# A change to a kernel

A Trainium2 kernel in raw Bass. Each change is traced through the code before it is run; then its result is given, and at the end why.

## The kernel

This version passes the check below. Parts that the changes do not touch are left out, as marked.

~~~python
from contextlib import ExitStack
import concourse.bass as bass
from concourse import mybir
F32 = mybir.dt.float32
BF16 = mybir.dt.bfloat16
I32 = mybir.dt.int32
U8 = mybir.dt.uint8
ALU = mybir.AluOpType
ACT = mybir.ActivationFunctionType
AX = mybir.AxisListType
P = 128
def bass_xattn_moe_twice(nc, x, ctx_in, bias, attn_mask, mask, pad_mask,
                         w0, b0, w_router, wi, wo, w1, b1, gate_w, gate_b, expert_w, expert_b, out):
    B, S, D = x.shape
    H, J = bias.shape[1], bias.shape[3]
    DK = D // H
    NE, _, F = wi.shape
    NG = gate_w.shape[0]
    CAP = 64
    NT = S // P
    FC = F // P
    HJ = H * J
    NC = -(-HJ // P)
    HJP = NC * P
# ... lines 25 to 35 left out
    MASKED = -1e30
    LAYERS = 2
    ROUTE0, ROUTE1 = 18, 24
    ctx = ExitStack()
    with ctx:
        def sb(name, shape, dt=F32):
            return ctx.enter_context(nc.sbuf_tensor(name, shape, dt))
# ... lines 43 to 46 left out
        X = sb("X", [P, B, NT, D])
        ident = sb("ident", [P, P])
# ... lines 49 to 57 left out
        W = sb("W", [P, 8, D])
        WT = sb("WT", [P, 8, D])
# ... lines 60 to 63 left out
        ctxR = sb("ctxR", [P, HJP])
# ... lines 65 to 73 left out
        BI = [sb(f"BI{g}", [P, H, 2, J]) for g in range(2)]
        MI = [sb(f"MI{g}", [P, 2, J], I32) for g in range(2)]
        MN = [sb(f"MN{g}", [P, 2, J], BF16) for g in range(2)]
# ... lines 77 to 84 left out
        a_st = sb("a_st", [P, NT, 6])
        a_mv = sb("a_mv", [P, NT, 2])
        a_ve = sb("a_ve", [P, NT])
        a_rs = sb("a_rs", [P, NT])
        a_xn = sb("a_xn", [P, NT, D])
        a_xT = sb("a_xT", [P, S])
        qT = sb("qT", [P, S])
        xr = sb("xr", [P, NT, D])
# ... lines 93 to 100 stand in the diff
        f_rs = sb("f_rs", [P, NT])
        f_xn = sb("f_xn", [P, NT, D])
        f_xT = sb("f_xT", [P, S])
        xh = sb("xh", [P, NT, D], BF16)
        xm = sb("xm", [P, NT, D], BF16)
        xl = sb("xl", [P, NT, D], BF16)
        r_m = sb("r_m", [P, NT])
# ... lines 108 to 117 left out
        r_c = sb("r_c", [P, NT, 2, NE])
        prio = sb("prio", [P, NT, NE])
        Dm = sb("Dm", [P, NT, NE, CAP], BF16)
# ... lines 121 to 127 stand in the diff
        acc = sb("acc", [P, NT, D])
        xres = acc
        bvb = a_xn[:, 0:LAYERS, :]
        SP3 = bank("SP3", [P, 3, 512])
        TB = [bank(f"TB{n}", [P, 512]) for n in range(2)]
        MB = bank("MB", [P, 512])
        HBK = bank("HBK", [P, 512])
        EBK = bank("EBK", [P, 512])
# ... lines 136 to 144 left out
        def static_first(run):
            return isinstance(run, int) and run == 0
        def wait_alone(eng, *waits):
            held = [(q, v if isinstance(v, int) else eng.to_reg(v)) for q, v in waits]
            eng.wait_ge(s["c_idn"], 1)
            for q, v in held:
                eng.wait_ge(q, v)
        def sl(t, run):
            return t[:, bass.ds(run, 1)]
# ... lines 154 to 196 left out
        def _(pool):
# ... lines 198 to 243 left out
            def rstd(aggr, mv, ve, rs, okv, okr, run):
                wait_alone(pool, (s[aggr], NT * (run + 1)))
                g.tensor_scalar(ve[:], mv[:, :, 1], EPS, None, ALU.add).then_inc(s[okv], 1)
                pool.wait_ge(s[okv], run + 1)
                g.tensor_tensor(rs[:], ve[:], half[:], ALU.pow).then_inc(s[okr], 1)
            def a_rstd(a):
                rstd("a_aggr", a_mv, a_ve, a_rs, "a_veps", "a_rstd", a)
            def f_rstd(f):
                rstd("f_aggr", f_mv, f_ve, f_rs, "f_veps", "f_rstd", f)
            def residual_bias(a, layer):
                if layer == 0:
                    pool.wait_ge(s["ld_x"], 16 * B)
# ... lines 256 to 273 stand in the diff
                                headmask[:].unsqueeze(2).broadcast_to([P, H, J]), ALU.mult).then_inc(s["k_kb1"], 1)
            def take_values(a):
                if static_first(a):
                    pool.wait_ge(s["k_vb"], 2 * B)
                else:
                    pool.wait_ge(s["pv"], NT * a)
                g.tensor_tensor(vals[:], sl(VB, a).rearrange("p o k (h d) -> p (o k) h d", h=HQ), rowmask[:],
                                ALU.mult).then_inc(s["a_vals"], 1)
            def shift(a, i):
                pool.wait_ge(s["rowmax"], NT * a + i + 1)
                S3 = SC[i % 2][:, 0:HJ].rearrange("p (h j) -> p h j", h=H)
                g.tensor_tensor(S3, S3, mx[i % 2][:].unsqueeze(2).broadcast_to([P, H, J]), ALU.subtract)\
                    .then_inc(s["shifted"], 1)
            def mask_attn(a):
                b = a - B
                if not static_first(b):
                    pool.wait_ge(s["added"], 2 * NT * a)
                g.tensor_tensor(amp[:], am[:], sl(padn, b).broadcast_to([P, NT, J]), ALU.add)\
                    .then_inc(s["ampok"], 1)
            def split_x(f):
                wait_alone(pool, (s["f_xnok"], NT * (f + 1)), *([] if static_first(f) else [(s["m_disp"], 2 * f)]))
                base = 4 * f
                g.tensor_copy(xh[:], f_xn[:]).then_inc(s["m_split"], 1)
                pool.wait_ge(s["m_split"], base + 1)
                g.tensor_tensor(xres[:], f_xn[:], xh[:], ALU.subtract).then_inc(s["m_split"], 1)
                wait_alone(pool, (s["m_split"], base + 2))
                g.tensor_copy(xm[:], xres[:]).then_inc(s["m_split"], 1)
                pool.wait_ge(s["m_split"], base + 3)
                g.tensor_tensor(xl[:], xres[:], xm[:], ALU.subtract).then_inc(s["m_split"], 1)
            def combine_weights(f, i):
                if static_first(f) and i == 0:
                    pool.wait_ge(s["k_v"], B)
                pool.wait_ge(s["m_D"], 2 * f + i // 2 + 1)
                if i >= 2 or not static_first(f):
                    pool.wait_ge(s["m_CT"], NT * f + i - 1)
# ... lines 309 to 353 stand in the diff
            act.wait_ge(s["k_ctxT"], 1)
            sc.copy(ctxT[:].rearrange("p b j -> p (b j)"), MB[:, 0:B * J]).then_inc(s["k_ctxTs"], 1)
            for n in range(2):
                act.wait_ge(s["k_w"], n + 1)
                sc.copy(WT[:, 4 * n:4 * n + 4, :].rearrange("p n d -> p (n d)"), [HBK, EBK][n][:])\
# ... lines 359 to 372 left out
            def softmax_exp(a, i):
                act.wait_ge(s["shifted"], NT * a + i + 1)
                sc.activation(SC[i % 2][:, 0:HJ], SC[i % 2][:, 0:HJ], ACT.Exp).then_inc(s["probs"], 1)
            def copy_PT(a, i):
                t = NT * a + i
                for n, (c0, c1) in enumerate(((0, 4), (4, 8), (8, NC))):
                    act.wait_ge(s["trE"], 3 * t + n + 1)
                    if n == 0 and not static_first(a if i == 0 else 1):
                        act.wait_ge(s["pv"], t)
                    sc.copy(PT[:, c0:c1, :].rearrange("p c t -> p (c t)"),
                            TB[n % 2][:, 0:(c1 - c0) * P]).then_inc(s["PTs"], 1)
            def route_exp(route, per, k, ok, ne, run):
                act.wait_ge(s[route], per * run + k)
                sc.activation(r_e[:, :, 0:ne], r_l[:, :, 0:ne], ACT.Exp).then_inc(s[ok], 1)
            def copy_ein(f, g):
# ... lines 388 to 400 stand in the diff
                sc.copy(eo[:, k].rearrange("p g d -> p (g d)"), EBK[:, 0:2 * D]).then_inc(s["m_eos"], 1)
# ... lines 402 to 462 stand in the diff
            pe.wait_ge(s["c_idn"], 1)
            pe.wait_ge(s["ld_ctx"], 16)
            for b in range(B):
                last = te.transpose(MB[:, b * J:(b + 1) * J], ctxn[:, b, :], ident[0:J, 0:J])
            last.then_inc(s["k_ctxT"], 1)
            pe.wait_ge(s["ld_w"], 16 * 8)
            for n in range(8):
                last = te.transpose([HBK, EBK][n // 4][:, (n % 4) * D:(n % 4 + 1) * D], W[:, n, :], ident[:])
# ... lines 471 to 483 left out
            def values(b):
# ... lines 485 to 490 left out
                for c in range(NC):
# ... lines 492 to 494 left out
                    last = te.matmul(o, ctxR[:, c * P:(c + 1) * P],
                                     wv[:, :, 32 * q0:32 * (q0 + len(ks))].rearrange("p l (k x) -> p l k x", x=32),
                                     start=True, stop=True)
                last.then_inc(s["k_v"], 1)
            values(0)
            with pe.Fori(1, B) as b:
# ... lines 501 to 503 left out
            pe.wait_ge(s["k_idb"], 1)
            def a_xTr(a):
# ... lines 506 to 512 stand in the diff
                pe.wait_ge(s["a_xTs"], a + 1)
                te.matmul(MB[:], WT[:, 4 * layer, :], a_xT[:], start=True, stop=True).then_inc(s["a_qok"], 1)
            def attn_scores(a, i, layer):
                t = NT * a + i
                g, r = i // 2, i % 2
                if i == 0:
                    pe.wait_ge(s["a_qTs"], a + 1)
# ... lines 520 to 524 left out
                for n, (h0, h1) in enumerate(BANKS):
# ... lines 526 to 529 left out
                    if layer == 0:
                        last = te.matmul(SP3[:, n, 0:(h1 - h0) * J], identb[:],
# ... lines 532 to 535 left out
            def turn_probs(a, i, n, c0, c1):
# ... lines 537 to 539 left out
                if n == 0 and not static_first(a if i == 0 else 1):
                    pe.wait_ge(s["PTs"], 3 * t)
                if n == 2:
                    pe.wait_ge(s["PTs"], 3 * t + 1)
                for c in range(c0, c1):
# ... lines 545 to 556 stand in the diff
                            q, c = BLOCKS[k]
                            mine = [j for j in range(NB) if BLOCKS[j][0] == q]
                            w = (vals, rowmask)[m][:, k].rearrange("p h d -> p (h d)")
                            last = te.matmul(MB[32 * q:32 * (q + 1), m * P:(m + 1) * P], w, PT[:, c, :],
                                             start=(k == mine[0]), stop=(k == mine[-1]))
# ... lines 562 to 578 stand in the diff
                pe.wait_ge(s["f_xTs"], f + 1)
                if static_first(f):
                    pe.wait_ge(s["ld_moe"], 48)
                for i in range(NT):
                    last = te.matmul(MB[:, i * NE:(i + 1) * NE], f_xT[:, i * P:(i + 1) * P], wr_s[:],
                                     start=True, stop=True)
                last.then_inc(s["m_logits"], 1)
# ... lines 586 to 596 stand in the diff
                        te.matmul(o, second[:], oh[:, t1].rearrange("p k e -> p (k e)"),
                                  start=False, stop=False, skip_group_check=True)
                        te.matmul(o[:, NE:], ones[:], oh[:, t0, 0, :], start=False, stop=False,
                                  skip_group_check=True)
                        last = te.matmul(o[:, NE:], ones[:], oh[:, t1, 0, :], start=False, stop=True,
                                         skip_group_check=True)
# ... lines 603 to 610 stand in the diff
                    for part in (xh, xm, xl):
                        last = te.matmul([HBK, EBK][g][:], part[:, i, :], Dm[:, i].rearrange("p e c -> p (e c)"),
# ... lines 613 to 629 stand in the diff
                else:
                    pe.wait_ge(s["m_hs"], NE * f + e)
                for c in range(FC):
                    last = te.matmul(HBK[:, c * P:(c + 1) * P], wi_s[:, e, c * P:(c + 1) * P],
                                     ein[:, e].rearrange("p g c -> p (g c)"), start=True, stop=True)
                last.then_inc(s["m_h"], 1)
            def down(f, k):
                pe.wait_ge(s["m_hs"], NE * f + 2 * k + 2)
                if k > 0:
                    pe.wait_ge(s["m_eos"], NE // 2 * f + k)
# ... lines 640 to 646 stand in the diff
                pe.wait_ge(s["m_eos"], NE // 2 * (f + 1))
                for i in (2 * n, 2 * n + 1):
                    for k in range(NE // 2):
                        last = te.matmul(HBK[:, i * D:(i + 1) * D], CT[:, i, k, :], eo[:, k, i // 2, :],
                                         start=(k == 0), stop=(k == NE // 2 - 1))
                if n == 1:
                    last.then_inc(s["m_comb"], 1)
            def logits1(f):
# ... lines 655 to 658 left out
                for i in range(NT):
                    last = te.matmul(MB[:, i * NG:(i + 1) * NG], f_xT[:, i * P:(i + 1) * P], gwT[:],
                                     start=True, stop=True)
                last.then_inc(s["n_logits"], 1)
            def expert_bias(f):
                m = f - B
# ... lines 665 to 670 stand in the diff
                    .then_inc(s["n_cwT"], 1)
                pe.wait_ge(s["n_cwTs"], m + 1)
                te.matmul(EBK[:], cwT[:], eb_s[:].rearrange("k i d -> k (i d)"), start=True, stop=True)\
                    .then_inc(s["n_bias"], 1)
            def experts(f, i):
                m = f - B
# ... lines 677 to 780 stand in the diff
            dve.wait_ge(s["c_ok"], 14)
            def block_kv(b):
                if static_first(b):
# ... lines 784 to 786 left out
                v.tensor_copy(ctxR[:, 0:HJ].rearrange("p (h j) -> p h j", h=H),
                              sl(ctxT, b).broadcast_to([P, H, J])).then_inc(s["k_rep"], 1)
# ... lines 789 to 806 left out
            for n in range(LAYERS):
                v.tensor_tensor(bo[:, n, :], bo[:, n, :], MB[:, n * D:(n + 1) * D], ALU.add).then_inc(s["k_bos"], 1)
            block_kv(0)
            with dve.Fori(1, B) as b:
# ... lines 811 to 842 stand in the diff
                    .then_inc(s["a_qTs"], 1)
            def softmax_max(a, i, layer):
# ... lines 845 to 847 left out
                if layer == 0 and r == 0:
                    dve.wait_ge(s[f"biasok{g}"], 32 * (a + 1))
# ... lines 850 to 853 left out
                for n, (h0, h1, k) in enumerate(((0, 2 * HB, 2), (2 * HB, H, 1))):
# ... lines 855 to 858 left out
                    i0 = SP3[:, 2 * n:2 * n + k, 0:hh * J].rearrange("p k (h j) -> p k h j", h=hh)
                    if layer == 0:
                        i1 = BI[g][:, h0:h1, r, :].rearrange("p (k h) j -> p k h j", k=k)
                    else:
                        i1 = amp[:, i:i + 1, :].unsqueeze(1).broadcast_to(shape)
                    v.tensor_tensor(o, i0, i1, ALU.add).then_inc(s["added"], 1)
                dve.wait_ge(s["added"], 2 * t + 2)
                S3 = S_[:, 0:HJ].rearrange("p (h j) -> p h j", h=H)
                v.tensor_reduce(mx[i % 2][:], S3, AX.X, ALU.max).then_inc(s["rowmax"], 1)
# ... lines 868 to 882 stand in the diff
                rk = rank[:, 0:ne].unsqueeze(1).broadcast_to(nb)
                bc = lambda z: z[:].unsqueeze(2).broadcast_to(nb)
                step(v.tensor_reduce(r_m[:], lg, AX.X, ALU.max))
                step(v.tensor_tensor(l_, lg, bc(r_m), ALU.subtract))
                dve.wait_ge(s[exp_ok], run + 1)
                step(v.tensor_reduce(r_s[:], e_, AX.X, ALU.add))
                step(v.reciprocal(r_r[:], r_s[:]))
# ... lines 890 to 905 left out
            def route0(f, st):
                dve.wait_ge(s["m_logits"], f + 1)
                top2(st, NE, oh[:, :, 0, :], oh[:, :, 1, :], 0,
# ... lines 909 to 915 stand in the diff
                    shape = [P, 2 * NE, CAP]
                    v.tensor_tensor(Dm[:, 2 * g:2 * g + 2].rearrange("p i e c -> p (i e) c"),
                                    iota1[:].unsqueeze(1).broadcast_to(shape),
                                    prio[:, 2 * g:2 * g + 2, :].rearrange("p i e -> p (i e)").unsqueeze(2)
                                    .broadcast_to(shape), ALU.is_equal).then_inc(s["m_D"], 1)
            def add_mixture(f):
                dve.wait_ge(s["m_comb"], f + 1)
                xo = sl(X, f).rearrange("p o i d -> p (o i d)")
                v.tensor_tensor(xo, xo, HBK[:], ALU.add).then_inc(s["m_out"], 1)
            def route1(f):
                m = f - B
                st = Steps("n_route", ROUTE1 * m)
# ... lines 928 to 948 left out
            def weigh_experts(f, i):
                m = f - B
                for e in range(NE):
                    n = e // 4
                    if e % 4 == 0:
                        dve.wait_ge(s["n_eo"], 2 * NT * m + 2 * i + n + 1)
                    ins = v.scalar_tensor_tensor(acc[:, i, :], [HBK, EBK][n][:, (e % 4) * D:(e % 4 + 1) * D],
                                                 cw[:, i, e:e + 1], acc[:, i, :], ALU.mult, ALU.add)
                    if e % 4 == 3:
                        ins.then_inc(s["n_used"], 1)
                        dve.wait_ge(s["n_used"], 2 * NT * m + 2 * i + n + 1)
# ... lines 960 to 1022 stand in the diff
        'L1_xattn_Wq', 'L1_xattn_bq', 'L1_xattn_Wk', 'L1_xattn_bk', 'L1_xattn_Wv', 'L1_xattn_bv',
# ... lines 1024 to 1046 left out
~~~

## The check

Each version is built for the chip and then run in the instruction-level simulator with its race detector on. The run must end, and the outputs must be finite and agree with the reference within bounds. A version can fail by a data race, a semaphore race, a deadlock, NaN or inf, wrong values, a read of memory that it has not written, or a refusal by the build. The simulator fills memory that was never written with NaN and refuses most reads of bytes that still belong to an earlier tile.

## Change 1, to the kernel above

~~~diff
--- before.py
+++ after.py
@@ -93,8 +93,7 @@
         SC = [sb(f"SC{n}", [P, HJP]) for n in range(2)]
         mx = [sb(f"mx{n}", [P, H]) for n in range(2)]
         PT = sb("PT", [P, NC, P])
-        rc = sb("rc", [P, P])
-        oT = sb("oT", [P, P])
+        rc, oT = (ctxR[:, HJP - 2 * P:HJP - P], ctxR[:, HJP - P:HJP])
         f_st = sb("f_st", [P, NT, 6])
         f_mv = sb("f_mv", [P, NT, 2])
         f_ve = sb("f_ve", [P, NT])
@@ -121,7 +120,7 @@
         Cm = ctxR[:, 0:2 * NE * CAP].rearrange("p (n e c) -> p n e c", n=2, e=NE)
         CT = sb("CT", [P, NT, NE // 2, P])
         ein = sb("ein", [P, NE, 2, CAP])
-        hT = [sb(f"hT{n}", [P, FC, 2, CAP]) for n in range(2)]
+        hT = [sb(f"hT{n}", [P, FC, 2, CAP]) for n in range(4)]
         eo = W[:].rearrange("p (k g) d -> p k g d", g=2)
         cw = sb("cw", [P, NT, NE])
         cwT = sb("cwT", [NT * NE, P])
@@ -256,18 +255,17 @@
                     if static_first(a):
                         pool.wait_ge(s["k_bos"], LAYERS)
                 else:
-                    pool.wait_ge(s["m_out"], a - B + 1)
+                    pool.wait_ge(s["m_out"], a - B + 2)
                 if not static_first(a):
                     pool.wait_ge(s["resid"], NT * a)
                 xin = sl(X, a - B * layer).rearrange("p o i d -> p (o i) d")
                 g.tensor_tensor(xr[:], xin, bo[:, layer:layer + 1, :].broadcast_to([P, NT, D]),
                                 ALU.add).then_inc(s["a_xrok"], 1)
-            def mask_out(a):
-                for gi in range(2):
-                    wait_alone(pool, (s[f"biasok{gi}"], 32 * (a + 1)),
-                               *([] if static_first(a) else [(s["scores"], 2 * NT * a)]))
-                    g.tensor_scalar(MN[gi][:], MI[gi][:], 0, MASKED, ALU.is_equal, ALU.mult)\
-                        .then_inc(s["maskn"], 1)
+            def mask_out(a, gi):
+                wait_alone(pool, (s[f"biasok{gi}"], 32 * (a + 1)),
+                           *([] if static_first(a) else [(s["scores"], 2 * NT * a)]))
+                g.tensor_scalar(MN[gi][:], MI[gi][:], 0, MASKED, ALU.is_equal, ALU.mult)\
+                    .then_inc(s["maskn"], 1)
             def block_keys(a):
                 g.tensor_tensor(sl(KB, a + B).rearrange("p o (h j) -> p (o h) j", h=H),
                                 kT[:, 1, bass.ds(a, 1), :].broadcast_to([P, H, J]),
@@ -309,45 +307,53 @@
                 g.tensor_tensor(Cm[:, i % 2], Dm[:, i],
                                 r_p[:, i, 0:NE].unsqueeze(2).broadcast_to([P, NE, CAP]),
                                 ALU.mult).then_inc(s["m_C"], 1)
-            def step(a, la, f, lf):
-                if a is not None:
+            def stretch(a, la, f, lf, m, lm):
+                A, F_ = la is not None, lf is not None
+                if A:
                     a_rstd(a)
-                if f is not None:
+                if F_:
+                    shift(f, 3)
+                if lm == 0:
+                    combine_weights(m, 2)
+                if la == 0:
+                    mask_out(a, 0)
+                if la == 1:
+                    mask_attn(a)
+                if lm == 0:
+                    combine_weights(m, 3)
+                if A:
+                    shift(a, 0)
+                if F_ and lf == 0:
+                    block_keys(f)
+                if A:
+                    take_values(a)
+                if F_:
                     f_rstd(f)
-                if a is not None:
+                if A:
                     residual_bias(a, la)
-                    if la == 0:
-                        mask_out(a)
-                    else:
-                        mask_attn(a)
-                    take_values(a)
-                    shift(a, 0)
                     shift(a, 1)
-                if f is not None and lf == 0:
+                if la == 0:
+                    mask_out(a, 1)
+                if lf == 0:
                     split_x(f)
+                if A:
+                    shift(a, 2)
+                if lf == 0:
                     combine_weights(f, 0)
                     combine_weights(f, 1)
-                if a is not None:
-                    shift(a, 2)
-                if f is not None and lf == 0:
-                    combine_weights(f, 2)
-                    combine_weights(f, 3)
-                if a is not None:
-                    shift(a, 3)
-                    if la == 0:
-                        block_keys(a)
-            step(0, 0, None, 0)
-            step(1, 0, 0, 0)
-            with pool.Fori(2, B) as a:
-                step(a, 0, a - 1, 0)
             pool.wait_ge(s["ld_am"], 32)
             g.tensor_scalar(padn[:], padb, -3e38, 2.0, ALU.mult, ALU.mult).then_inc(s["k_pad"], 1)
             pool.wait_ge(s["k_pad"], 1)
-            step(B, 1, B - 1, 0)
-            step(B + 1, 1, B, 1)
-            with pool.Fori(2, B) as n:
-                step(n + B, 1, n + B - 1, 1)
-            step(None, 1, 2 * B - 1, 1)
+            stretch(0, 0, None, None, None, None)
+            stretch(1, 0, 0, 0, None, None)
+            with pool.Fori(2, B) as a:
+                stretch(a, 0, a - 1, 0, a - 2, 0)
+            stretch(B, 1, B - 1, 0, B - 2, 0)
+            stretch(B + 1, 1, B, 1, B - 1, 0)
+            with pool.Fori(B + 2, 2 * B) as a:
+                stretch(a, 1, a - 1, 1, a - 2, 1)
+            stretch(None, None, 2 * B - 1, 1, 2 * B - 2, 1)
+            stretch(None, None, None, None, 2 * B - 1, 1)
         @block.scalar
         def _(act):
             sc = nc.scalar
@@ -388,13 +394,12 @@
                 act.wait_ge(s["m_disp"], 2 * f + g + 1)
                 sc.copy(ein[:, :, g, :], [HBK, EBK][g][:].rearrange("p (e c) -> p e c", e=NE))\
                     .then_inc(s["m_eins"], 1)
-            def copy_CT(f):
-                for i in range(NT):
-                    act.wait_ge(s["m_CT"], NT * f + i + 1)
-                    sc.copy(CT[:, i].rearrange("p k t -> p (k t)"), [HBK, EBK][i % 2][:]).then_inc(s["m_CTs"], 1)
+            def copy_CT(f, i):
+                act.wait_ge(s["m_CT"], NT * f + i + 1)
+                sc.copy(CT[:, i].rearrange("p k t -> p (k t)"), [HBK, EBK][i % 2][:]).then_inc(s["m_CTs"], 1)
             def gelu(f, e):
                 act.wait_ge(s["m_h"], NE * f + e + 1)
-                sc.activation(hT[e % 2][:].rearrange("p c g s -> p (c g s)"), HBK[:], ACT.Gelu_apprx_tanh)\
+                sc.activation(hT[e % 4][:].rearrange("p c g s -> p (c g s)"), HBK[:], ACT.Gelu_apprx_tanh)\
                     .then_inc(s["m_hs"], 1)
             def copy_eo(f, k):
                 act.wait_ge(s["m_eo"], NE // 2 * f + k + 1)
@@ -402,61 +407,68 @@
             def copy_cwT(f):
                 act.wait_ge(s["n_cwT"], f - B + 1)
                 sc.copy(cwT[:], EBK[0:NT * NE, 0:P]).then_inc(s["n_cwTs"], 1)
-            def step(a, la, f, lf, t):
-                A, M, T = a is not None, f is not None, t is not None
-                if T:
-                    gelu(t, 4)
-                    gelu(t, 5)
+            def stretch(a, la, f, lf, m, lm):
+                A, F_ = la is not None, lf is not None
                 if A:
                     a_xTcopy(a)
-                if T:
-                    gelu(t, 6)
-                    copy_eo(t, 2)
-                    gelu(t, 7)
-                    copy_eo(t, 3)
-                if M:
+                if F_:
+                    copy_PT(f, 2)
+                if lm == 0:
+                    copy_ein(m, 0)
+                    copy_ein(m, 1)
+                if F_:
+                    softmax_exp(f, 3)
+                if lm == 0:
+                    copy_CT(m, 0)
+                    copy_CT(m, 1)
+                    copy_CT(m, 2)
+                if F_:
+                    copy_PT(f, 3)
+                if lm == 0:
+                    copy_CT(m, 3)
+                    gelu(m, 0)
+                    gelu(m, 1)
+                    gelu(m, 2)
+                    copy_eo(m, 0)
+                    gelu(m, 3)
+                if A:
+                    softmax_exp(a, 0)
+                if lm == 0:
+                    copy_eo(m, 1)
+                if A:
+                    copy_PT(a, 0)
+                if F_:
                     f_xTcopy(f)
-                if A:
-                    softmax_exp(a, 0)
-                if M and lf == 0:
+                if lf == 0:
                     route_exp("m_route", ROUTE0, 2, "m_exp", NE, f)
-                if M and lf == 1:
+                if lf == 1:
                     route_exp("n_route", ROUTE1, 3, "n_exp", NG, f - B)
                 if A:
-                    copy_PT(a, 0)
                     softmax_exp(a, 1)
-                if M and lf == 1:
+                if lm == 0:
+                    gelu(m, 4)
+                    gelu(m, 5)
+                    gelu(m, 6)
+                    copy_eo(m, 2)
+                    gelu(m, 7)
+                if A:
+                    copy_PT(a, 1)
+                if lm == 0:
+                    copy_eo(m, 3)
+                if A:
+                    softmax_exp(a, 2)
+                if lf == 1:
                     copy_cwT(f)
-                if M and lf == 0:
-                    copy_ein(f, 0)
-                if A:
-                    copy_PT(a, 1)
-                if M and lf == 0:
-                    copy_ein(f, 1)
-                    copy_CT(f)
-                if A:
-                    softmax_exp(a, 2)
-                    copy_PT(a, 2)
-                    softmax_exp(a, 3)
-                if M and lf == 0:
-                    gelu(f, 0)
-                if A:
-                    copy_PT(a, 3)
-                if M and lf == 0:
-                    gelu(f, 1)
-                    gelu(f, 2)
-                    copy_eo(f, 0)
-                    gelu(f, 3)
-                    copy_eo(f, 1)
-            step(0, 0, None, 0, None)
-            step(1, 0, 0, 0, None)
+            stretch(0, 0, None, None, None, None)
+            stretch(1, 0, 0, 0, None, None)
             with act.Fori(2, B) as a:
-                step(a, 0, a - 1, 0, a - 2)
-            step(B, 1, B - 1, 0, B - 2)
-            step(B + 1, 1, B, 1, B - 1)
-            with act.Fori(2, B) as n:
-                step(n + B, 1, n + B - 1, 1, None)
-            step(None, 1, 2 * B - 1, 1, None)
+                stretch(a, 0, a - 1, 0, a - 2, 0)
+            stretch(B, 1, B - 1, 0, B - 2, 0)
+            stretch(B + 1, 1, B, 1, B - 1, 0)
+            with act.Fori(B + 2, 2 * B) as a:
+                stretch(a, 1, a - 1, 1, a - 2, 1)
+            stretch(None, None, 2 * B - 1, 1, 2 * B - 2, 1)
+            stretch(None, None, None, None, 2 * B - 1, 1)
         @block.tensor
         def _(pe):
             te = nc.tensor
@@ -506,7 +518,7 @@
                 for i in range(NT):
                     pe.wait_ge(s["a_xnok"], NT * a + i + 1)
                     if i == 0 and not static_first(a):
-                        pe.wait_ge(s["resid"], NT * a)
+                        pe.wait_ge(s["resid"], NT * a - 2)
                     last = te.transpose(MB[:, i * P:(i + 1) * P], a_xn[:, i, :], ident[:])
                 last.then_inc(s["a_xTok"], 1)
             def query(a, layer):
@@ -545,12 +557,13 @@
                     last = te.transpose(TB[n % 2][:, (c - c0) * P:(c - c0 + 1) * P],
                                         SC[i % 2][:, c * P:(c + 1) * P], ident[:])
                 last.then_inc(s["trE"], 1)
-            def weigh_values(a, i, free):
+            def weigh_values(a, i):
                 t = NT * a + i
                 if i == 0:
                     pe.wait_ge(s["a_vals"], a + 1)
+                else:
+                    pe.wait_ge(s["resid"], NT * a + i)
                 pe.wait_ge(s["PTs"], 3 * t + 3)
-                pe.wait_ge(*free)
                 for m in range(2):
                     for n, ks in enumerate(ROUNDS):
                         for k in ks:
@@ -562,17 +575,15 @@
                 last.then_inc(s["pv"], 1)
             def project(a, i, layer):
                 pe.wait_ge(s["normed"], NT * a + i + 1)
-                te.matmul(MB[:, 0:D], oT[:], WT[:, 4 * layer + 3, :], start=True, stop=True)\
+                te.matmul(MB[:, 2 * P:2 * P + D], oT, WT[:, 4 * layer + 3, :], start=True, stop=True)\
                     .then_inc(s["proj"], 1)
             def turn(a, i):
                 turn_probs(a, i, 0, 0, 4)
                 turn_probs(a, i, 1, 4, 8)
                 turn_probs(a, i, 2, 8, NC)
-            def f_xTr(f, free):
+            def f_xTr(f):
                 for i in range(NT):
                     pe.wait_ge(s["f_xnok"], NT * f + i + 1)
-                    if i == 0:
-                        pe.wait_ge(*free)
                     last = te.transpose(MB[:, i * P:(i + 1) * P], f_xn[:, i, :], ident[:])
                 last.then_inc(s["f_xTok"], 1)
             def logits0(f):
@@ -586,11 +597,11 @@
             def positions(f):
                 pe.wait_ge(s["m_route"], ROUTE0 * f + 16)
                 if not static_first(f):
-                    pe.wait_ge(s["m_eos"], NE // 2 * f)
+                    pe.wait_ge(s["m_eos"], NE // 2 * f - 1)
                 for g in range(2):
                     t0, t1 = 2 * g, 2 * g + 1
                     for i, first in ((t0, incl), (t1, incl)):
-                        o = EBK[:, i * 2 * NE:(i + 1) * 2 * NE]
+                        o = EBK[:, 2 * P + i * 2 * NE:2 * P + (i + 1) * 2 * NE]
                         second = strict if i == t0 else incl
                         te.matmul(o, first[:], oh[:, t0].rearrange("p k e -> p (k e)"),
                                   start=True, stop=False, skip_group_check=True)
@@ -603,8 +614,8 @@
                 last.then_inc(s["m_cum"], 1)
             def dispatch(f, g):
                 pe.wait_ge(s["m_split"], 4 * f + 4)
-                if g == 0 and not static_first(f):
-                    pe.wait_ge(s["m_out"], f)
+                if g == 0:
+                    pe.wait_ge(s["m_out"], f + 1)
                 pe.wait_ge(s["m_D"], 2 * f + g + 1)
                 n = 0
                 for i in (2 * g, 2 * g + 1):
@@ -613,17 +624,16 @@
                                          start=(n == 0), stop=(n == 5))
                         n += 1
                 last.then_inc(s["m_disp"], 1)
-            def turn_C(f, i0, i1):
-                for i in range(i0, i1):
-                    pe.wait_ge(s["m_C"], NT * f + i + 1)
-                    if i < 2:
-                        pe.wait_ge(s["m_eins"], 2 * f + i + 1)
-                    else:
-                        pe.wait_ge(s["m_CTs"], NT * f + i - 1)
-                    for k in range(NE // 2):
-                        last = te.transpose([HBK, EBK][i % 2][:, k * P:(k + 1) * P],
-                                            Cm[:, i % 2, 2 * k:2 * k + 2, :].rearrange("p e c -> p (e c)"), ident[:])
-                    last.then_inc(s["m_CT"], 1)
+            def turn_C(f, i):
+                pe.wait_ge(s["m_C"], NT * f + i + 1)
+                if i < 2:
+                    pe.wait_ge(s["m_eins"], 2 * f + i + 1)
+                else:
+                    pe.wait_ge(s["m_CTs"], NT * f + i - 1)
+                for k in range(NE // 2):
+                    last = te.transpose([HBK, EBK][i % 2][:, k * P:(k + 1) * P],
+                                        Cm[:, i % 2, 2 * k:2 * k + 2, :].rearrange("p e c -> p (e c)"), ident[:])
+                last.then_inc(s["m_CT"], 1)
             def up(f, e):
                 if e == 0:
                     pe.wait_ge(s["m_CTs"], NT * f + NT)
@@ -640,7 +650,7 @@
                 for g in range(2):
                     for c in range(FC):
                         for q in range(2):
-                            last = te.matmul(EBK[q * CAP:(q + 1) * CAP, g * D:(g + 1) * D], hT[q][:, c, g, :],
+                            last = te.matmul(EBK[q * CAP:(q + 1) * CAP, g * D:(g + 1) * D], hT[(2 * k + q) % 4][:, c, g, :],
                                              wo_s[:, 2 * k + q, c, :], start=(c == 0), stop=(c == FC - 1))
                 last.then_inc(s["m_eo"], 1)
             def combine(f, n):
@@ -665,6 +675,7 @@
                 pe.wait_ge(s["n_route"], ROUTE1 * (m + 1))
                 if static_first(m):
                     pe.wait_ge(s["m_eos"], NE // 2 * B)
+                    pe.wait_ge(s["m_out"], B + 1)
                 else:
                     pe.wait_ge(s["n_used"], 2 * NT * m)
                 te.transpose(EBK[0:NT * NE, 0:P], cw[:].rearrange("p i e -> p (i e)"), ident[:])\
@@ -677,104 +688,115 @@
                 for n in range(2):
                     if i == 0:
                         pe.wait_ge(s["n_acc"], m + 1)
-                        if static_first(m):
-                            pe.wait_ge(s["m_out"], B)
-                        else:
-                            pe.wait_ge(s["n_used"], 2 * NT * m)
                     else:
                         pe.wait_ge(s["n_used"], 2 * NT * m + 2 * (i - 1) + n + 1)
                     te.matmul([HBK, EBK][n][:], f_xT[:, i * P:(i + 1) * P],
                               ew_s[:, 4 * n:4 * n + 4, :].rearrange("p e d -> p (e d)"),
                               start=True, stop=True).then_inc(s["n_eo"], 1)
-            def step(a, la, f, lf, t):
-                A, M, T = a is not None, f is not None, t is not None
-                M0, M1 = M and lf == 0, M and lf == 1
-                if T:
-                    up(t, 4)
-                    up(t, 5)
-                if M:
-                    project(f, NT - 1, 0 if isinstance(f, int) and f < B or lf == 0 else 1)
+            def stretch(a, la, f, lf, m, lm):
+                A, F_ = la is not None, lf is not None
+                if F_:
+                    project(f, 1, lf)
+                    attn_scores(f, 3, lf)
                 if A:
                     a_xTr(a)
-                if T:
-                    down(t, 2)
+                if F_:
+                    turn(f, 2)
+                if lm == 0:
+                    dispatch(m, 0)
                 if A:
                     query(a, la)
-                if T:
-                    up(t, 6)
+                if lm == 0:
+                    dispatch(m, 1)
+                if lm == 1:
+                    experts(m, 0)
+                if F_:
+                    if A:
+                        pe.wait_ge(s["a_qTs"], a + 1)
+                    weigh_values(f, 2)
+                if lm == 0:
+                    turn_C(m, 0)
+                if F_:
+                    project(f, 2, lf)
                 if A:
                     attn_scores(a, 0, la)
-                if T:
-                    up(t, 7)
-                    down(t, 3)
-                if M:
-                    f_xTr(f, (s["a_qTs"], a + 1) if A else (s["resid"], NT * 2 * B))
-                if T:
-                    combine(t, 0)
-                if M0:
+                if lm == 0:
+                    turn_C(m, 1)
+                    turn_C(m, 2)
+                if lm == 1:
+                    experts(m, 1)
+                if F_:
+                    turn(f, 3)
+                if lm == 0:
+                    turn_C(m, 3)
+                    up(m, 0)
+                if lm == 1:
+                    experts(m, 2)
+                if F_:
+                    weigh_values(f, 3)
+                if lm == 0:
+                    up(m, 1)
+                    up(m, 2)
+                    down(m, 0)
+                    up(m, 3)
+                if lm == 1:
+                    experts(m, 3)
+                if F_:
+                    project(f, 3, lf)
+                if A:
+                    attn_scores(a, 1, la)
+                if lm == 0:
+                    down(m, 1)
+                if A:
+                    turn(a, 0)
+                if F_:
+                    f_xTr(f)
+                if lf == 0:
                     logits0(f)
-                if M1:
+                if lf == 1:
                     logits1(f)
-                if T:
-                    combine(t, 1)
-                if A:
-                    attn_scores(a, 1, la)
-                    turn(a, 0)
-                    weigh_values(a, 0, (s["m_route"], ROUTE0 * f + 2) if M0 else
-                                 (s["n_route"], ROUTE1 * (f - B) + 1) if M1 else (s["a_qTs"], a + 1))
-                if M0:
+                if A:
+                    if lf == 0:
+                        pe.wait_ge(s["m_route"], ROUTE0 * f + 2)
+                    if lf == 1:
+                        pe.wait_ge(s["n_route"], ROUTE1 * (f - B) + 1)
+                    weigh_values(a, 0)
+                if lm == 0:
+                    up(m, 4)
+                    up(m, 5)
+                    up(m, 6)
+                    down(m, 2)
+                if A:
+                    project(a, 0, la)
+                if lf == 0:
                     positions(f)
-                if M1:
+                if A:
+                    attn_scores(a, 2, la)
+                if lm == 0:
+                    up(m, 7)
+                if A:
+                    turn(a, 1)
+                if lm == 0:
+                    if lf == 0:
+                        pe.wait_ge(s["m_route"], ROUTE0 * f + 17)
+                    down(m, 3)
+                if A:
+                    weigh_values(a, 1)
+                if lm == 0:
+                    combine(m, 0)
+                    combine(m, 1)
+                if lf == 1:
                     expert_bias(f)
-                if A:
-                    attn_scores(a, 2, la)
-                if M0:
-                    dispatch(f, 0)
-                if M1:
-                    experts(f, 0)
-                if A:
-                    turn(a, 1)
-                    project(a, 0, la)
-                if M0:
-                    dispatch(f, 1)
-                if M1:
-                    experts(f, 1)
-                if A:
-                    weigh_values(a, 1, (s["resid"], NT * a + 1))
-                if M0:
-                    turn_C(f, 0, 4)
-                if A:
-                    attn_scores(a, 3, la)
-                    turn(a, 2)
-                    project(a, 1, la)
-                if M1:
-                    experts(f, 2)
-                if M0:
-                    up(f, 0)
-                if A:
-                    weigh_values(a, 2, (s["resid"], NT * a + 2))
-                    turn(a, 3)
-                    project(a, 2, la)
-                if M1:
-                    experts(f, 3)
-                if M0:
-                    up(f, 1)
-                    down(f, 0)
-                if A:
-                    weigh_values(a, 3, (s["resid"], NT * a + 3))
-                if M0:
-                    up(f, 2)
-                    up(f, 3)
-                    down(f, 1)
-            step(0, 0, None, 0, None)
-            step(1, 0, 0, 0, None)
+            stretch(0, 0, None, None, None, None)
+            stretch(1, 0, 0, 0, None, None)
             with pe.Fori(2, B) as a:
-                step(a, 0, a - 1, 0, a - 2)
-            step(B, 1, B - 1, 0, B - 2)
-            step(B + 1, 1, B, 1, B - 1)
-            with pe.Fori(2, B) as n:
-                step(n + B, 1, n + B - 1, 1, None)
-            step(None, 1, 2 * B - 1, 1, None)
+                stretch(a, 0, a - 1, 0, a - 2, 0)
+            stretch(B, 1, B - 1, 0, B - 2, 0)
+            stretch(B + 1, 1, B, 1, B - 1, 0)
+            with pe.Fori(B + 2, 2 * B) as a:
+                stretch(a, 1, a - 1, 1, a - 2, 1)
+            stretch(None, None, 2 * B - 1, 1, 2 * B - 2, 1)
+            stretch(None, None, None, None, 2 * B - 1, 1)
         @block.vector
         def _(dve):
             v = nc.vector
@@ -811,32 +833,41 @@
                 block_kv(b)
             dve.wait_ge(s["k_kb"], B)
             dve.wait_ge(s["k_vb"], 2 * B)
-            def layer_norm(pre, st, mv, rs, xn, run, b, freed, split=None):
-                xin = sl(X, b).rearrange("p o i d -> p (o i) d")
-                for i in range(NT):
-                    v.bn_stats(st[:, i, :], xin[:, i, :]).then_inc(s[pre + "_stats"], 1)
+            v.memset(r_m[:], 0.0).then_inc(s["m_out"], 1)
+            def x_of(run, layer):
+                return sl(X, run - B * layer).rearrange("p o i d -> p (o i) d")
+            def statistics(pre, st, mv, run, layer, i0, i1):
+                for i in range(i0, i1):
+                    v.bn_stats(st[:, i, :], x_of(run, layer)[:, i, :]).then_inc(s[pre + "_stats"], 1)
+            def aggregate(pre, st, mv, run):
                 for i in range(NT):
                     wait_alone(dve, (s[pre + "_stats"], NT * run + i + 1))
                     v.bn_aggr(mv[:, i, :], st[:, i, :]).then_inc(s[pre + "_aggr"], 1)
+            def layer_norm(pre, mv, rs, xn, run, layer):
                 if not static_first(run):
-                    dve.wait_ge(s[freed], run)
-                    if split is not None:
-                        dve.wait_ge(s["m_split"], split)
+                    dve.wait_ge(s[pre + "_xTok"], run)
+                    if pre == "f":
+                        dve.wait_ge(s["m_split"], 4 * run if layer == 0 else 4 * B)
                 dve.wait_ge(s[pre + "_rstd"], run + 1)
                 for i in range(NT):
-                    v.tensor_scalar(xn[:, i, :], xin[:, i, :], mv[:, i, 0:1], rs[:, i:i + 1],
+                    v.tensor_scalar(xn[:, i, :], x_of(run, layer)[:, i, :], mv[:, i, 0:1], rs[:, i:i + 1],
                                     ALU.subtract, ALU.mult).then_inc(s[pre + "_xnok"], 1)
+            def a_stats(a, layer):
+                if layer == 1:
+                    wait_alone(dve, (s["m_out"], a - B + 2))
+                elif static_first(a):
+                    dve.wait_ge(s["ld_x"], 16 * B)
+                statistics("a", a_st, a_mv, a, layer, 0, NT)
+                aggregate("a", a_st, a_mv, a)
             def a_norm(a, layer):
-                if layer == 0:
-                    if static_first(a):
-                        dve.wait_ge(s["ld_x"], 16 * B)
-                else:
-                    dve.wait_ge(s["m_out"], a - B + 1)
-                layer_norm("a", a_st, a_mv, a_rs, a_xn, a, a - B * layer, "a_xTok")
+                layer_norm("a", a_mv, a_rs, a_xn, a, layer)
+            def f_stats(f, layer, i0, i1):
+                wait_alone(dve, (s["resid"], NT * f + i1))
+                statistics("f", f_st, f_mv, f, layer, i0, i1)
+                if i1 == NT:
+                    aggregate("f", f_st, f_mv, f)
             def f_norm(f, layer):
-                dve.wait_ge(s["resid"], NT * (f + 1))
-                layer_norm("f", f_st, f_mv, f_rs, f_xn, f, f - B * layer, "f_xTok",
-                           4 * f if layer == 0 else 4 * B)
+                layer_norm("f", f_mv, f_rs, f_xn, f, layer)
             def scale_q(a, layer):
                 dve.wait_ge(s["a_qok"], a + 1)
                 v.tensor_scalar(qT[:], MB[:], bcol[:, 3 * layer:3 * layer + 1], SCALE, ALU.add, ALU.mult)\
@@ -868,15 +899,15 @@
             def normalise(a, i):
                 t = NT * a + i
                 dve.wait_ge(s["pv"], t + 1)
-                v.reciprocal(rc[:], MB[:, P:2 * P]).then_inc(s["recips"], 1)
+                v.reciprocal(rc, MB[:, P:2 * P]).then_inc(s["recips"], 1)
                 dve.wait_ge(s["recips"], t + 1)
-                v.tensor_tensor(oT[:], MB[:, 0:P], rc[:], ALU.mult).then_inc(s["normed"], 1)
+                v.tensor_tensor(oT, MB[:, 0:P], rc, ALU.mult).then_inc(s["normed"], 1)
             def add_residual(a, i, layer):
                 dve.wait_ge(s["proj"], NT * a + i + 1)
                 if i == 0:
                     dve.wait_ge(s["a_xrok"], a + 1)
                 xo = sl(X, a - B * layer).rearrange("p o i d -> p (o i) d")
-                v.tensor_tensor(xo[:, i, :], MB[:, 0:D], xr[:, i, :], ALU.add).then_inc(s["resid"], 1)
+                v.tensor_tensor(xo[:, i, :], MB[:, 2 * P:2 * P + D], xr[:, i, :], ALU.add).then_inc(s["resid"], 1)
             def top2(step, ne, o1, o2, k, lg, exp_ok, run):
                 nb = [P, NT, ne]
                 l_, e_, p_, p2, q_, k_ = (z[:, :, 0:ne] for z in (r_l, r_e, r_p, r_p2, r_q, r_k))
@@ -909,7 +940,7 @@
                      MB[:, 0:NT * NE].rearrange("p (i e) -> p i e", i=NT), "m_exp", f)
             def slots(f, st):
                 dve.wait_ge(s["m_cum"], f + 1)
-                st(v.tensor_tensor(r_c[:].rearrange("p i k e -> p (i k e)"), EBK[:, 0:NT * 2 * NE],
+                st(v.tensor_tensor(r_c[:].rearrange("p i k e -> p (i k e)"), EBK[:, 2 * P:2 * P + NT * 2 * NE],
                                    oh[:].rearrange("p i k e -> p (i k e)"), ALU.mult))
                 st(v.tensor_tensor(prio[:], r_c[:, :, 0, :], r_c[:, :, 1, :], ALU.add))
                 for g in range(2):
@@ -960,63 +991,69 @@
                     else:
                         ins.then_inc(s["n_sum"], 1)
                         dve.wait_ge(s["n_sum"], 6 * (NT * m + i) + 3 * n + e % 4 + 1)
-            def step(a, la, f, lf, t):
-                A, M, T = a is not None, f is not None, t is not None
-                M0, M1 = M and lf == 0, M and lf == 1
-                lp = 0 if isinstance(f, int) and f < B or lf == 0 else 1
-                if M:
-                    normalise(f, NT - 1)
+            def stretch(a, la, f, lf, m, lm):
+                A, F_ = la is not None, lf is not None
+                if A:
+                    a_stats(a, la)
+                if F_:
+                    add_residual(f, 1, lf)
+                    softmax_max(f, 3, lf)
                 if A:
                     a_norm(a, la)
-                if M:
-                    add_residual(f, NT - 1, lp)
+                if lm == 1:
+                    weigh_experts(m, 0)
+                if A:
+                    scale_q(a, la)
+                if F_:
+                    normalise(f, 2)
+                if lm == 1:
+                    weigh_experts(m, 1)
+                if F_:
+                    add_residual(f, 2, lf)
+                if A:
+                    softmax_max(a, 0, la)
+                if lm == 1:
+                    weigh_experts(m, 2)
+                if F_:
+                    normalise(f, 3)
+                if lm == 1:
+                    weigh_experts(m, 3)
+                if F_:
+                    f_stats(f, lf, 0, NT - 1)
+                    add_residual(f, 3, lf)
+                    f_stats(f, lf, NT - 1, NT)
+                if A:
+                    softmax_max(a, 1, la)
+                if F_:
                     f_norm(f, lf)
-                if A:
-                    scale_q(a, la)
-                    softmax_max(a, 0, la)
-                if M0:
+                if lf == 0:
                     st = Steps("m_route", ROUTE0 * f)
                     route0(f, st)
-                if M1:
+                if lf == 1:
                     route1(f)
-                if T:
-                    add_mixture(t)
-                if A:
-                    softmax_max(a, 1, la)
+                if A:
                     normalise(a, 0)
-                if M0:
+                    add_residual(a, 0, la)
+                if lf == 0:
                     slots(f, st)
                     assert st.n == ROUTE0
-                if M1:
+                if A:
+                    softmax_max(a, 2, la)
+                    normalise(a, 1)
+                if lm == 0:
+                    add_mixture(m)
+                if lf == 1:
                     start_acc(f)
-                if A:
-                    softmax_max(a, 2, la)
-                if M1:
-                    weigh_experts(f, 0)
-                if A:
-                    add_residual(a, 0, la)
-                    normalise(a, 1)
-                if M1:
-                    weigh_experts(f, 1)
-                if A:
-                    softmax_max(a, 3, la)
-                    add_residual(a, 1, la)
-                if M1:
-                    weigh_experts(f, 2)
-                if A:
-                    normalise(a, 2)
-                    add_residual(a, 2, la)
-                if M1:
-                    weigh_experts(f, 3)
-            step(0, 0, None, 0, None)
-            step(1, 0, 0, 0, None)
+            stretch(0, 0, None, None, None, None)
+            stretch(1, 0, 0, 0, None, None)
             with dve.Fori(2, B) as a:
-                step(a, 0, a - 1, 0, a - 2)
-            step(B, 1, B - 1, 0, B - 2)
-            step(B + 1, 1, B, 1, B - 1)
-            with dve.Fori(2, B) as n:
-                step(n + B, 1, n + B - 1, 1, None)
-            step(None, 1, 2 * B - 1, 1, None)
+                stretch(a, 0, a - 1, 0, a - 2, 0)
+            stretch(B, 1, B - 1, 0, B - 2, 0)
+            stretch(B + 1, 1, B, 1, B - 1, 0)
+            with dve.Fori(B + 2, 2 * B) as a:
+                stretch(a, 1, a - 1, 1, a - 2, 1)
+            stretch(None, None, 2 * B - 1, 1, 2 * B - 2, 1)
+            stretch(None, None, None, None, 2 * B - 1, 1)
 _INS = ['x', 'ctx_1024', 'fside_Bx16xSxS2_0', 'fside_SxS2_0', 'mask_BxSxS2_ik1', 'mask_BxS2_bf0',
         'L0_xattn_Wq', 'L0_xattn_bq', 'L0_xattn_Wk', 'L0_xattn_bk', 'L0_xattn_Wv', 'L0_xattn_bv',
         'L0_xattn_Wo', 'L0_xattn_bo', 'L0_ffn_w_router', 'L0_ffn_wi', 'L0_ffn_wo',
~~~

### Trace

1. The diff, hunk by hunk.
- `rc`, `oT` become the last two 128-column slices of `ctxR`.
- `hT` goes from 2 to 4 buffers.
- `residual_bias` waits `m_out` one higher, and `mask_out` takes one `gi`.
- Pool, ACT, PE and DVE each get a `stretch(a, la, f, lf, m, lm)` with f=a-1, m=a-2. `padn` moves ahead of the loops.
- `gelu` and `down` index `hT` mod 4; `copy_CT` and `turn_C` go per tile.
- `a_xTr` waits `resid` NT*a-2. `weigh_values` waits `resid` itself. `project` writes MB columns 256:384.
- `positions` uses EBK 256:320 and waits `m_eos` 4f-1. `dispatch` waits `m_out` f+1.
- `expert_bias` gains an `m_out` B+1 wait, and `experts` loses its i=0 waits on `m_out` and `n_used`.
- DVE gets a memset of `r_m` that increments `m_out`, and the layer norm is split into statistics and normalisation.

2. `ctxR` aliasing. `Cm` takes columns 0:2*NE*CAP = 0:1024 (8 experts, CAP 64). `rc` starts at HJP-256. Does it reach into `Cm`? The split `(8, NC)` gives NC >= 9; at NC=10, `rc` is 1024:1152 and clear, while at NC=9 it would start at 896. H and J are not printed with their values, so this stays a small residual risk. First use: DVE passes `dve.wait_ge(s["k_vb"], 2 * B)` before any `normalise`, after the matmuls that read `ctxR`. `oT` as an AP in SBUF is a legal stationary operand.

3. `m_out` counts. The memset makes 1, and `add_mixture(m)` then makes m+2. `dispatch(m,0)` waits m+1: for m=0 the memset alone meets it, for m=3 mixture 2 does, which is HBK's last reader. `residual_bias` and `a_stats` wait a-B+2, which is mixture a-B. `expert_bias` waits B+1, all B mixtures. All increments come from DVE. Stretch B needs mixture 0, produced with a=2 in an earlier stretch if B>=3; the old text also needed that.

4. MB, middle trip a=3, f=2. `a_xTr(3)` waits `resid` 10 = 4*2+2, so `add_residual(2,1)` has read MB. `query` follows `a_xTs`. PE waits `a_qTs` 4 before `weigh_values(2,2)`, so `scale_q` has read. `project(2,2)` waits `normed`, so DVE is off the bank when PE writes 256:384. `weigh_values(2,3)` waits `resid` 4*2+3 = 11. `f_xTr` dropped its explicit wait; `f_xnok` comes after `f_stats(f, lf, NT - 1, NT)`, which waits `resid` 12. `weigh_values(3,0)` waits `m_route` +2, the two logits reads. In stretch 0, `attn_scores(0,0)` has waited for `a_qTs`. MB closes.

5. EBK: can `positions(f)` meet `copy_eo` or `down(m,3)`? `positions` waits `m_eos` 4f-1 = 4m+3, so `copy_eo(m,2)` is done. `down(m,3)` writes 0:256 of the same bank, and the Trainium skill's PSUM page says different columns of one bank still collide between engines. PE first waits `m_route` ROUTE0*f+17; `positions` needs step 16, the EBK read by `r_c` is step 17 and `prio` is 18. So DVE has left the bank. Clearing bits with `start=True` harms no open group, since the position sums have ended. `dispatch(m,1)` waits `m_D` 2m+2, after that read. Closed.

6. `hT`. `gelu(m,4)` writes hT[0], read by `down(m,0)`; `up(m,4)` is issued after `down(m,0)`, and the Trainium skill's TensorE page has matmuls complete in program order, so `m_h` covers it. `gelu(m,6)` follows `down(m,1)`, and `gelu(m+1,2)` follows `down(m,3)`. `down` k=1 reads buffers 2 and 3, k=3 the same. Growth is 4 KiB less 1 KiB if FC=4; the total cannot be formed.

7. `Dm` and `r_p` now outlive their stretch: `combine_weights(m,2)` and `(m,3)` read them while DVE heads for `route0(f)`. Can DVE overwrite first? `route0(f)` waits `m_logits`; PE issues `logits0(f)` after `turn_C(m,3)`, which waits `m_C` 4m+4. Ordered. `Cm`: `combine_weights(f,0)` waits `m_CT` 4f-1 = 4m+3, so `turn_C(m,2)` has finished. `f_xT` in layer 1: `f_xTcopy(f)` follows `f_xTok`, issued after `experts(m,3)`. `cw`: `route1(f)` follows `weigh_experts(m,3)` on DVE, and `start_acc` has followed the bias matmul.

8. Deadlock walk, layer 0. Pool `combine_weights(m,2)` needs `turn_C(m,0)`, which needs `a_qTs` from DVE `scale_q(a)`, which needs `a_rstd(a)`, first in Pool. `attn_scores(a,0)` needs `mask_out(a,0)`, which needs `scores` through tile (f,3); PE does that second. `turn(f,3)` needs ACT past `copy_CT` 0..2, whose transposes come earlier in PE. `take_values(a)` needs `pv` 4a, `weigh_values(f,3)`, whose path needs only `combine_weights(m,3)` and `shift(a,0)` or earlier Pool work. `f_rstd` then meets DVE `f_norm`. `attn_scores(a,2)` needs `mask_out(a,1)`, after `shift(a,1)` on `attn_scores(a,1)`. `positions` needs `copy_eo(m,2)`, behind `gelu` 4..6 and `softmax_exp(a,1)`, all fed. `turn(a,1)` ends with `copy_PT(a,1)`, behind `gelu(m,7)`, and `up(m,7)` is earlier. `down(m,3)` needs `slots`, earlier than `normalise(a,1)`. No cycle.

9. Layer 1. `experts(m,0)` waits `n_acc` m+1; for its first m, `expert_bias` had already waited `m_out` B+1, later ones `n_used` 2*NT*m, so HBK is free. DVE `weigh_experts(m,0)` stands before `scale_q`, and PE issues `experts(m,0)` before waiting `a_qTs`. `experts(m,1)` sits after `project(f,2)` and `attn_scores(a,0)`, fed by `normalise(f,2)`, ahead of `weigh_experts(m,1)`. The last stretch (m=2B-1) has only experts. No cycle.

10. Hidden waits. The score waits on `maskn` and `k_kb1` in `attn_scores` are left out. A wait there for both masks, or for all B key blocks, would stall, since `mask_out(a,1)` and `block_keys(f)` now come after `shift(a,0)`. Likewise the early `ld_am` wait depends on the left-out load order. The local `g, r` fit per-half waits, but this cannot be settled from the printed lines.

11. Layer norm. `f_stats(f, lf, 0, NT-1)` waits `resid` NT*f+3, and `add_residual(f,2)` precedes it on DVE; the fourth tile waits 4. `bn_aggr` waits each count. `f_norm` waits `f_xTok` and `m_split` 4*run, so `f_xn` is free. `split_x(f)` waits `m_disp` 2f, met by `dispatch(m,1)` earlier in the stretch.

12. Weighing up: every printed hazard has a wait that closes it. The riskiest new access is `down(m,3)` beside the position sums in EBK, closed by `pe.wait_ge(s["m_route"], ROUTE0 * f + 17)`. Remaining doubt lies in left-out waits (a stall) and the width of `ctxR`. The forecast is a pass.

Verdict before the run: it passes the check (chance of passing: 76 in 100).

### Result

The version passed the check.

## Why change 1 passed

A near version failed with a data race:

~~~text
PsumBankConflict: PSUM bank conflict (core 0): PE WRITE(MB) and the earlier DVE READ(MB) both use PSUM bank 5, partitions 0-31, and nothing orders them: the earlier instruction is DVE instruction #51 and engine PE is only synchronized with DVE instructions through #50.
Prior Instruction I-3592 : DVE TensorTensor wait:S[a_xrok]>=1 out=[dt.float32@X_set:[[2048, 128], [1, 128]]] in=[dt.float32@MB_set+256:[[512, 128], [1, 128]], dt.float32@xr_set:[[512, 128], [1, 128]]] op=AluOpType.add  update:S[resid]++1
[cut]
~~~

From that version to this one:

~~~diff
--- before.py
+++ after.py
@@ -562,4 +562,6 @@
                 if i == 0:
                     pe.wait_ge(s["a_vals"], a + 1)
+                else:
+                    pe.wait_ge(s["resid"], NT * a + i)
                 pe.wait_ge(s["PTs"], 3 * t + 3)
                 for m in range(2):
@@ -574,6 +576,4 @@
             def project(a, i, layer):
                 pe.wait_ge(s["normed"], NT * a + i + 1)
-                if i > 0:
-                    pe.wait_ge(s["resid"], NT * a + i)
                 te.matmul(MB[:, 2 * P:2 * P + D], oT, WT[:, 4 * layer + 3, :], start=True, stop=True)\
                     .then_inc(s["proj"], 1)
@@ -597,4 +597,6 @@
             def positions(f):
                 pe.wait_ge(s["m_route"], ROUTE0 * f + 16)
+                if not static_first(f):
+                    pe.wait_ge(s["m_eos"], NE // 2 * f - 1)
                 for g in range(2):
                     t0, t1 = 2 * g, 2 * g + 1
@@ -776,4 +778,6 @@
                     turn(a, 1)
                 if lm == 0:
+                    if lf == 0:
+                        pe.wait_ge(s["m_route"], ROUTE0 * f + 17)
                     down(m, 3)
                 if A:
@@ -851,5 +855,5 @@
             def a_stats(a, layer):
                 if layer == 1:
-                    dve.wait_ge(s["m_out"], a - B + 2)
+                    wait_alone(dve, (s["m_out"], a - B + 2))
                 elif static_first(a):
                     dve.wait_ge(s["ld_x"], 16 * B)
@@ -859,5 +863,5 @@
                 layer_norm("a", a_mv, a_rs, a_xn, a, layer)
             def f_stats(f, layer, i0, i1):
-                dve.wait_ge(s["resid"], NT * f + i1)
+                wait_alone(dve, (s["resid"], NT * f + i1))
                 statistics("f", f_st, f_mv, f, layer, i0, i1)
                 if i1 == NT:
@@ -1031,9 +1035,9 @@
                     normalise(a, 0)
                     add_residual(a, 0, la)
-                    softmax_max(a, 2, la)
                 if lf == 0:
                     slots(f, st)
                     assert st.n == ROUTE0
                 if A:
+                    softmax_max(a, 2, la)
                     normalise(a, 1)
                 if lm == 0:
~~~

`weigh_values(a, 1)` is where the change could most easily have broken. `project` now writes `MB[:, 2 * P:2 * P + D]` and `add_residual` reads those columns, while `weigh_values` writes columns 0:256 of the same bank. Disjoint columns do not help: the PSUM page of the Trainium skill says that two engines on one bank and quadrant collide whichever bytes they touch, and the message reports bank 5, partitions 0-31.

In the stretch, PE issues `project(a, 0, la)`, `turn(a, 1)`, `weigh_values(a, 1)`; DVE reads with `add_residual(a, 0, la)`. The passing code holds PE at `pe.wait_ge(s["resid"], NT * a + i)` inside `weigh_values`: 4a+1 for tile 1, the increment of that very read.

The near version had that wait only in `project` for `i > 0`, after the `weigh_values` of the same tile. Its message names DVE #51, with `a_xrok>=1`, input `MB_set+256`, `X_set` from offset 0 and `resid` incremented: `add_residual(0, 0, 0)`. PE was synchronized through #50, likely the `normed` product that `project(0, 0)` waits for. The PE write is not named; likely it is `weigh_values(0, 1)`. The other differing lines (the waits added in `positions` and before `down(m, 3)`, the two `wait_alone` calls, the moved `softmax_max(a, 2, la)`) are not tested by the failure shown.

On a chip. No chip run of this version is shown, and a pass in the simulator leaves that open.

The trace in hindsight. The forecast was right. Step 4 decided it, but thinly: it recounted `resid` for `weigh_values(2,3)` as 11 and wrote "MB closes" without taking tile 1, where the near version failed. The same line gives 4*2+1 = 9 there. Step 12 put the main risk in EBK; that wait is sound, but the shown failure was in MB.

Steps 8 and 9 rested partly on left-out lines (`attn_scores`, `start_acc`). The pass settles, for this simulator and these inputs, the open doubts of steps 2 and 10: the `ctxR` tail, the hidden mask and key-block waits, and the early `ld_am` wait caused no failure.

To carry over. When a matmul's output moves to other columns of a PSUM bank that is still shared, check each later PE write to that bank for a wait on the DVE read, placed before the first such write.
